# FFN weight rounding moved from a separate prologue phase into the attention slots of the first batch, with new staging buffers, load queue and engine split

A Trainium2 kernel in raw Bass, reviewed for correctness before it was run.

## The reference

~~~python
import numpy as np
import jax
import jax.numpy as jnp
def _softmax(x, axis=-1):
    return jax.nn.softmax(x, axis=axis)
def _gelu(x):
    return jax.nn.gelu(x, approximate=True)
def _silu(x):
    return jax.nn.silu(x)
def _sigmoid(x):
    return jax.nn.sigmoid(x)
def _layernorm(x, axis=-1, eps=1e-05):
    m = jnp.mean(x, axis=axis, keepdims=True)
    v = jnp.var(x, axis=axis, keepdims=True)
    return (x - m) / jnp.sqrt(v + eps)
def _scatter_add(tgt, idx, src, axis=0):
    return tgt.at[idx].add(src)
def _segment_sum(src, seg, n):
    return jax.ops.segment_sum(src, seg, n)
kernel_name = 'mk_flamingo_gated_d1_seqx_r4_00dab9'
def setup_inputs(seed: int=0):
    np.random.seed(seed)
    _w = jnp.asarray
    def _rec_inputs():
        import jax
        import jax.numpy as jnp
        _rk = jax.random.key(seed)
        x = 7.22e-05 + 1 * jax.random.normal(jax.random.fold_in(_rk, 1), (4, 512, 512), jnp.float32)
        _lenS = 512 - jax.random.randint(jax.random.fold_in(_rk, 7), (4,), 0, max(1, 512 // 4) + 1, jnp.int32)
        _lenS2 = 512 - jax.random.randint(jax.random.fold_in(_rk, 8), (4,), 0, max(1, 512 // 4) + 1, jnp.int32)
        _ctx_512P = jax.random.normal(jax.random.fold_in(_rk, 11), (4, 16, 128), jnp.float32)
        _ctx_512c = jax.random.dirichlet(jax.random.fold_in(_rk, 511), 0.3 * jnp.ones((16,), jnp.float32), (4, 512))
        _ctx_512t = jnp.einsum('bsk,bkd->bsd', _ctx_512c, _ctx_512P)
        _ctx_512t = _ctx_512t * jax.lax.rsqrt(jnp.mean(jnp.square(_ctx_512t)) + 1e-12) * 0.953939
        ctx_512 = -0.000514642 + 1.00011 * (_ctx_512t + 0.3 * jax.random.normal(jax.random.fold_in(_rk, 611), (4, 512, 128), jnp.float32))
        _g = jax.random.normal(jax.random.fold_in(_rk, 9001), (2, 1), jnp.float32)
        _g = jnp.sign(_g) * jnp.maximum(jnp.abs(_g), 1.0) + (_g == 0) * 1.0
        g_xattn = _g[0]
        g_ffn = _g[1]
        return (x, ctx_512, g_xattn, g_ffn)
    x, ctx_512, g_xattn, g_ffn = _rec_inputs()
    def _L0_xattn_setup():
        import jax, jax.numpy as jnp
        import numpy as np
        B, S, H, NH, L = (2, 512, 512, 16, 128)
        HD = H // NH
        key = jax.random.key(seed)
        k1, k2, k3, k4, k5 = jax.random.split(key, 5)
        scale = 0.02
        return {'q': jax.random.normal(k1, (B, S, H), dtype=jnp.float32), 'latent_kv': jax.random.normal(k2, (B, S, L), dtype=jnp.float32), 'Wq': jax.random.normal(k3, (H, H), dtype=jnp.float32) * scale, 'Wkv_expand': jax.random.normal(k4, (2 * H, L), dtype=jnp.float32) * scale, 'Wout': jax.random.normal(k5, (H, H), dtype=jnp.float32) * scale}
    _L0_xattn_all = _L0_xattn_setup()
    _L0_xattn_in = {k: v for k, v in _L0_xattn_all.items() if k in ('Wq', 'Wkv_expand', 'Wout')}
    del _L0_xattn_all
    def _L0_ffn_setup():
        import jax, jax.numpy as jnp
        import numpy as np
        BF16 = jnp.bfloat16
        E4M3 = jnp.float8_e4m3fn
        FEATURES = 512
        HIDDEN = 2048
        B, S = (4, 512)
        def _qdot(x, w, out_dtype=BF16):
            return jnp.dot(x.astype(E4M3), w.astype(E4M3), preferred_element_type=out_dtype)
        key = jax.random.key(seed)
        k1, k2, k3 = jax.random.split(key, 3)
        x = jax.random.normal(k1, (B, S, FEATURES), dtype=BF16)
        w_gating = jax.random.normal(k2, (2, FEATURES, HIDDEN), dtype=jnp.float32) / np.sqrt(FEATURES)
        w_linear = jax.random.normal(k3, (HIDDEN, FEATURES), dtype=jnp.float32) / np.sqrt(HIDDEN)
        return {'x': x, 'w_gating': w_gating, 'w_linear': w_linear}
    _L0_ffn_all = _L0_ffn_setup()
    _L0_ffn_in = {k: v for k, v in _L0_ffn_all.items() if k in ('w_gating', 'w_linear')}
    del _L0_ffn_all
    return {'x': x, 'ctx_512': ctx_512, 'g_xattn': g_xattn, 'g_ffn': g_ffn, 'L0_xattn_Wq': _L0_xattn_in['Wq'], 'L0_xattn_Wkv_expand': _L0_xattn_in['Wkv_expand'], 'L0_xattn_Wout': _L0_xattn_in['Wout'], 'L0_ffn_w_gating': _L0_ffn_in['w_gating'], 'L0_ffn_w_linear': _L0_ffn_in['w_linear']}
def reference(x, ctx_512, g_xattn, g_ffn, L0_xattn_Wq, L0_xattn_Wkv_expand, L0_xattn_Wout, L0_ffn_w_gating, L0_ffn_w_linear):
    import jax
    import jax.numpy as jnp
    def _L0_xattn_ref(q, latent_kv, Wq, Wkv_expand, Wout):
        import jax, jax.numpy as jnp
        import numpy as np
        B, S, H, NH, L = (2, 512, 512, 16, 128)
        HD = H // NH
        b, sq, _ = q.shape
        sk = latent_kv.shape[1]
        qp = q @ Wq.T
        kv = latent_kv @ Wkv_expand.T
        k, v = jnp.split(kv, 2, axis=-1)
        qh = qp.reshape(b, sq, NH, HD).transpose(0, 2, 1, 3)
        kh = k.reshape(b, sk, NH, HD).transpose(0, 2, 1, 3)
        vh = v.reshape(b, sk, NH, HD).transpose(0, 2, 1, 3)
        inv_sqrt_d = 1.0 / jnp.sqrt(jnp.float32(HD))
        scores = jnp.einsum('bhqd,bhkd->bhqk', qh, kh) * inv_sqrt_d
        causal = jnp.tril(jnp.ones((sq, sk), dtype=bool))
        scores = jnp.where(causal, scores, jnp.finfo(scores.dtype).min)
        attn = jax.nn.softmax(scores, axis=-1)
        out = jnp.einsum('bhqk,bhkd->bhqd', attn, vh)
        out = out.transpose(0, 2, 1, 3).reshape(b, sq, H)
        return out @ Wout.T
    def _L0_ffn_ref(x, w_gating, w_linear):
        import jax, jax.numpy as jnp
        import numpy as np
        BF16 = jnp.bfloat16
        E4M3 = jnp.float8_e4m3fn
        FEATURES = 512
        HIDDEN = 2048
        B, S = (4, 512)
        def _qdot(x, w, out_dtype=BF16):
            return jnp.dot(x.astype(E4M3), w.astype(E4M3), preferred_element_type=out_dtype)
        ff_gate = _qdot(x, w_gating[0])
        gate_value = jax.nn.gelu(ff_gate)
        ff1 = _qdot(x, w_gating[1])
        activations = gate_value * ff1
        outputs = _qdot(activations, w_linear)
        return outputs
    x = x + jnp.tanh(g_xattn[0]) * _L0_xattn_ref(_layernorm(x, axis=-1), ctx_512, L0_xattn_Wq, L0_xattn_Wkv_expand, L0_xattn_Wout)
    x = x + jnp.tanh(g_ffn[0]) * _L0_ffn_ref(_layernorm(x, axis=-1), L0_ffn_w_gating, L0_ffn_w_linear)
    return x
_drawn_inputs = setup_inputs
def setup_inputs(seed=0):
    import zlib
    import numpy as np
    out = dict(_drawn_inputs(seed))
    spreads = {}
    factors = {'L0_xattn_Wq': 13.393}
    for name, (base, spread) in spreads.items():
        noise = np.random.default_rng([zlib.crc32(name.encode()), seed]).standard_normal(out[name].shape)
        drawn = base * np.exp(spread * noise) if base else spread * noise
        out[name] = jnp.asarray(drawn.astype(out[name].dtype))
    for name, factor in factors.items():
        out[name] = (out[name] * factor).astype(out[name].dtype)
    return out
~~~

## The kernel before

This version passed the check below.

Parts that the change does not touch are left out, as marked.

~~~python
from contextlib import ExitStack
from itertools import count
import concourse.bass as bass
from concourse import mybir
F32 = mybir.dt.float32
F32R = mybir.dt.float32r
F16 = mybir.dt.float16
BF16 = mybir.dt.bfloat16
FP8 = mybir.dt.float8e4
U16 = mybir.dt.uint16
ALU = mybir.AluOpType
ACT = mybir.ActivationFunctionType
AX = mybir.AxisListType
P = 128
HEADS_IN_GROUP = 4
HD = P // HEADS_IN_GROUP
PARTS = 3 * HD
STACK = PARTS + 2
W_SCALE = -(2.0**-20)
A_SCALE = 2.0**-8
EPS = 1e-5
MASKED = -1.0e30
LEAST_MAGIC = 1.5 * 2.0**-6
BITS_MAGIC = 1.5 * 2.0**30
SLOT = "K Q S00 S01 S10 M0 S11 M1 V0 M2 S20 M3 S21 M4 V1 M5 S30 M6 S31 M7 V2 M8 M9 M10 M11 T V3".split()
# ... lines 26 to 28 left out
def flamingo_layer(nc, x, ctxT, g_xattn, g_ffn, wqT, wkvT, woT, w_gating, w_linear, out):
    B, S, D = x.shape
    L = ctxT.shape[1]
    F = w_linear.shape[0]
    TT = S // P
    KD = D // P
    GROUPS = D // P
    FT = F // P
    SCALE = float(HD) ** -0.5
    assert L == P and S == 512 and D == 512 and TT == 4 and GROUPS == 4
    MAX_UNITS = [(q, h, 2) for q in (0, 1) for h in (0, 2)] + [(q, h, 1) for q in (2, 3) for h in range(4)]
    NM = len(MAX_UNITS)
    FULL_RATE = 256
    def number(n, g):
        return GROUPS * n + g
    def stack_turn(n, g):
        return 2 * n + g // 2 + 1
    pieces = [("gating", i, k) for i in range(2) for k in range(KD)] + [("linear", j, 0) for j in range(FT // 4)]
    with ExitStack() as stack:
        def sb(name, shape, dt):
            return stack.enter_context(nc.sbuf_tensor(name, shape, dt))
        def sem(name):
            return stack.enter_context(nc.semaphore(name))
        wq_hi, wq_lo = (sb(f"wq_{s}", [P, KD, D], F32R) for s in ("hi", "lo"))
        wkv_hi, wkv_lo = (sb(f"wkv_{s}", [P, 2 * D], F32R) for s in ("hi", "lo"))
        wo_hi, wo_lo = (sb(f"wo_{s}", [P, KD, D], F32R) for s in ("hi", "lo"))
        w_up = sb("w_up", [P, KD, 2, F], BF16)
# ... lines 56 to 70 left out
                 big[:, 2048:2048 + 1536].rearrange("p (h q) -> p h q", h=4)]
        row_max = sb("row_max", [P, TT * HEADS_IN_GROUP], F32)
        neg_hi, neg_lo = (sb(f"neg_{s}", [TT * HEADS_IN_GROUP, P], F32R) for s in ("hi", "lo"))
        att = sb("att", [P, S], F32)
        attT_hi, attT_lo = (sb(f"attT_{s}", [P, GROUPS, S], F32R) for s in ("hi", "lo"))
        h2T = att[:, :].bitcast(FP8).rearrange("p (k t) -> p k t", k=KD)
        aT = big[:, :].bitcast(F16).rearrange("p (j t) -> p j t", j=FT)
        q_part = [sb(f"q_part_{s}", [P, S], F32R) for s in ("hi", "lo")]
        gelu, y_bf = ([half[:, 256 * i:256 * i + 256].bitcast(BF16) for i in range(2)] for half in q_part)
        w_raw = [big[:, 512 * i:512 * i + 512] for i in range(8)]
        w_magic = gelu + y_bf
        ident = sb("ident", [P, P], F32)
        ident_bf = sb("ident_bf", [P, P], BF16)
        mask_bf = sb("mask_bf", [P, P], BF16)
        ones = sb("ones", [P, HD], F32)
        gate_raw = sb("gate_raw", [P, 2], F32)
        gate = sb("gate", [P, 2], F32)
        stats = sb("stats", [P, 2, 6], F32)
        moments = sb("moments", [P, 2, 2], F32)
        rstd = sb("rstd", [P, 2], F32)
        table_loader = sb("table_loader", [P, 2], F32)
        minus_half = sb("minus_half", [P, 1], F32)
        psum = [stack.enter_context(nc.psum_tensor(f"scoresT{i}", [P, 2, 512], F32)) for i in range(2)]
        work = [stack.enter_context(nc.psum_tensor(f"work{i}", [P, 512], F32)) for i in range(2)]
        ps_att = stack.enter_context(nc.psum_tensor("ps_att", [P, 512], F32))
        ps_sum = stack.enter_context(nc.psum_tensor("ps_sum", [P, 512], F32))
        ps_h2T = [ps_att, ps_sum]
        consts_ready = sem("consts_ready")
        const_step = sem("const_step")
        ones_ready = sem("ones_ready")
        gates_in = sem("gates_in")
        gates_ready = sem("gates_ready")
        wq_in, wkv_in, wo_in = sem("wq_in"), sem("wkv_in"), sem("wo_in")
        w_hi_ready = sem("w_hi_ready")
        w_lo_ready = sem("w_lo_ready")
        piece_in = [sem(f"piece_in{i}") for i in range(2)]
        magic_step = sem("magic_step")
        magic_ready = sem("magic_ready")
        scaled_ready = sem("scaled_ready")
        conv_step_dve = sem("conv_step_dve")
        conv_step_pool = sem("conv_step_pool")
        conv_dve = sem("conv_dve")
        conv_pool = sem("conv_pool")
        x_in = [sem(f"x_in{i}") for i in range(2)]
        x_res_in = sem("x_res_in")
# ... lines 116 to 135 left out
        held_values = count()
        def wait_apart(queue, semaphore, value):
            if not isinstance(value, int):
                with queue.register(f"{semaphore.name}_{next(held_values)}") as held:
                    queue.reg_mov(held, value)
                    queue.wait_ge(consts_ready, 3)
                    queue.wait_ge(semaphore, held)
                return
            queue.wait_ge(consts_ready, 3)
            queue.wait_ge(semaphore, value)
        def round_chunk(engine, queue, c, step, done):
            kind, a, k = pieces[c // 4]
            if kind == "gating":
                dst = w_up[:, k, a, 512 * (c % 4):512 * (c % 4) + 512]
            else:
                dst = w_down[:, 4 * a + c % 4, :]
            engine.tensor_tensor(w_raw[c % 8], w_magic[c % 4], w_raw[c % 8], ALU.add).then_inc(step, 1)
            queue.wait_ge(step, c // 2 + 1)
            engine.tensor_tensor(dst, w_magic[c % 4], w_raw[c % 8], ALU.subtract).then_inc(done, 1)
        @block.sync
        def _(sp):
            def load_x_tile(n, tt):
                sp.dma_start(x_tile[tt % 2][:, :],
                             x[bass.ds(n, 1), P * tt:P * tt + P, :].rearrange("a p d -> (a p) d")
                             ).then_inc(x_in[tt % 2], 16)
            def load_ctx(n):
                sp.dma_start(ctx_raw[:, :], ctxT[bass.ds(n, 1), :, :].rearrange("a p s -> (a p) s")
                             ).then_inc(ctx_in, 16)
            def load_x_res(n):
                sp.dma_start(x_res[:, :, :], x[bass.ds(n, 1), :, :].rearrange("a (t p) d -> (a p) t d", p=P)
                             ).then_inc(x_res_in, 16)
            def to_stack(dst, part, src, done):
                sp.dma_start(dst[HD * part:HD * part + HD, :, :].bitcast(F32), src[:, :].bitcast(F32)
                             ).then_inc(done, 16)
            def stack_keys(n, g):
                dst, done = k_stack[g % 2], k_stacked[g % 2]
                sp.wait_ge(k_hi_ready, number(n, g) + 1)
                to_stack(dst, 0, k_part[0], done)
                to_stack(dst, 1, k_part[0], done)
                sp.wait_ge(k_lo_ready, number(n, g) + 1)
                to_stack(dst, 2, k_part[1], done)
            def stack_queries(n, g):
                dst, done = q_stack[g % 2], q_stacked[g % 2]
                sp.wait_ge(q_hi_ready, number(n, g) + 1)
                to_stack(dst, 0, q_part[0], done)
                to_stack(dst, 2, q_part[0], done)
                sp.wait_ge(q_lo_ready, number(n, g) + 1)
                to_stack(dst, 1, q_part[1], done)
            def stack_rows(n, g):
                for i, part in enumerate((neg_hi, neg_lo)):
                    sp.wait_ge(neg_ready, 2 * number(n, g) + 1 + i)
                    sp.dma_start(q_stack[g % 2][PARTS + i:PARTS + i + 1, :, :].bitcast(F32), part[:, :].bitcast(F32)
                                 ).then_inc(rows_stacked[g % 2], 16)
            def load_piece(i):
                kind, a, k = pieces[i]
                if i >= 2:
                    sp.wait_ge(conv_dve, 2 * (i - 1))
                    sp.wait_ge(conv_pool, 2 * (i - 1))
                half = big[:, 2048 * (i % 2):2048 * (i % 2) + 2048]
                if kind == "gating":
                    sp.dma_start(half, w_gating[a, P * k:P * k + P, :]).then_inc(piece_in[i % 2], 16)
                else:
                    sp.dma_start(half.rearrange("p (j d) -> p j d", j=4),
                                 w_linear[4 * P * a:4 * P * a + 4 * P, :].rearrange("(j p) d -> p j d", p=P)
                                 ).then_inc(piece_in[i % 2], 16)
            load_x_tile(0, 0)
            load_x_tile(0, 1)
            load_ctx(0)
            sp.dma_start(wkv_raw, wkvT[:, :]).then_inc(wkv_in, 16)
            sp.dma_start(wq_raw.rearrange("p (k o) -> p k o", k=KD), wqT.rearrange("(k p) o -> p k o", p=P)
                         ).then_inc(wq_in, 16)
            for i, g_in in enumerate((g_xattn, g_ffn)):
                sp.dma_start(gate_raw[:, i:i + 1], g_in.rearrange("(o a) -> o a", o=1).broadcast_to([P, 1])
                             ).then_inc(gates_in, 16)
            for tt in (2, 3):
                sp.wait_ge(h1T_ps, tt - 1)
                load_x_tile(0, tt)
            sp.dma_start(wo_raw.rearrange("p (k o) -> p k o", k=KD), woT.rearrange("(k p) o -> p k o", p=P)
                         ).then_inc(wo_in, 16)
            load_piece(0)
            load_piece(1)
            for g in range(2):
                stack_keys(0, g)
                stack_queries(0, g)
                if g == 0:
                    stack_rows(0, 0)
            for i in range(2, len(pieces)):
                load_piece(i)
            def batch(n, last):
                wait_apart(sp, out_stored, 64 * n)
                load_x_res(n)
                if not last:
                    sp.wait_ge(h2T_ps, TT * n)
                    load_x_tile(n + 1, 0)
                    load_x_tile(n + 1, 1)
                    sp.wait_ge(ctx_lo_ready, n + 1)
                    load_ctx(n + 1)
                for g in range(GROUPS):
                    if g == 1 and not last:
                        for tt in (2, 3):
                            sp.wait_ge(h1T_ps, TT * (n + 1) + tt - 1)
                            load_x_tile(n + 1, tt)
                    if g < 2 or not last:
                        wait_apart(sp, scores_ps, 8 * number(n, g + 1))
                        stack_keys(n, g + 2)
                        stack_queries(n, g + 2)
                    if g < 3 or not last:
                        stack_rows(n, g + 1)
                for tt in range(TT):
                    sp.wait_ge(out_ready, TT * n + tt + 1)
                    sp.dma_start(out[bass.ds(n, 1), P * tt:P * tt + P, :].rearrange("a p d -> (a p) d"),
                                 x_res[:, tt, :]).then_inc(out_stored, 16)
            batch(0, False)
            with sp.Fori(1, B - 1) as n:
                batch(n, False)
            batch(B - 1, True)
            sp.wait_ge(out_stored, 64 * B)
        @block.tensor
        def _(pe):
            def three_products(dst, pairs, first=True, final=True):
                terms = [(a, b) for s_hi, s_lo, m_hi, m_lo in pairs for a, b in
                         ((s_hi, m_hi), (s_hi, m_lo), (s_lo, m_hi))]
# ... lines 258 to 267 left out
            def project_keys(n, g):
                if g % GROUPS == 0:
                    pe.wait_ge(ctx_hi_ready, n + g // GROUPS + 1)
                    pe.wait_ge(ctx_lo_ready, n + g // GROUPS + 1)
                f = slice(P * (g % GROUPS), P * (g % GROUPS) + P)
                three_products(work[0][:, :], [(wkv_hi[:, f], wkv_lo[:, f], ctx_hi[:, :], ctx_lo[:, :])]
                               ).then_inc(k_ps, 1)
            def project_queries(n, g):
                if g % GROUPS == 0:
                    pe.wait_ge(hT_hi_ready, TT * (n + g // GROUPS + 1))
                    pe.wait_ge(hT_lo_ready, TT * (n + g // GROUPS + 1))
                f = slice(P * (g % GROUPS), P * (g % GROUPS) + P)
                three_products(work[1][:, :], [(wq_hi[:, k, f], wq_lo[:, k, f], hT_hi[:, k, :], hT_lo[:, k, :])
                                               for k in range(KD)]).then_inc(q_ps, 1)
            def project_values(n, tt):
                t = slice(P * tt, P * tt + P)
# ... lines 284 to 374 left out
            def slot(n, g, order):
                for what in order:
# ... lines 377 to 412 left out
                    elif kind == "Q":
                        if g == 0:
                            pe.wait_ge(q_lo_ready, number(n, 2))
                        elif g == 2:
                            pe.wait_ge(hT_lo_ready, TT * (n + 1) + 4)
# ... lines 418 to 431 left out
            pe.wait_ge(w_hi_ready, 1)
            pe.wait_ge(w_lo_ready, 1)
            pe.wait_ge(hT_lo_ready, 3)
            project_keys(0, 0)
            pe.wait_ge(w_hi_ready, 2)
            pe.wait_ge(w_lo_ready, 2)
            pe.wait_ge(hT_lo_ready, 4)
            project_queries(0, 0)
            for tt in range(TT):
                if tt == 0:
                    pe.wait_ge(k_lo_ready, 1)
                elif tt == 1:
                    pe.wait_ge(q_lo_ready, 1)
                else:
                    pe.wait_ge(v_ready, tt - 1)
                project_values(0, tt)
            for u in range(NM):
                if u < 2:
                    pe.wait_ge(v_ready, 3 + u)
                max_unit(0, 0, u)
            transpose_max(0, 0)
            project_keys(0, 1)
            pe.wait_ge(neg_ready, 2)
            project_queries(0, 1)
            pe.wait_ge(conv_dve, 2 * len(pieces))
            pe.wait_ge(conv_pool, 2 * len(pieces))
            pe.wait_ge(w_hi_ready, 3)
            pe.wait_ge(w_lo_ready, 3)
            def batch(n, last):
                slot(n, 0, SLOT)
                slot(n, 1, SLOT if last else SLOT_1)
                slot(n, 2, [s for s in SLOT if s not in ("K", "Q")] if last else SLOT_2)
                slot(n, 3, [s for s in SLOT_3 if s[0] in "SV"] if last else SLOT_3)
                for tt in range(2):
                    if not last:
# ... lines 467 to 473 left out
                    pe.wait_ge(x2_ready, TT * n + tt - 1)
                    project_out(n, tt, range(GROUPS))
                    transpose_h2(n, tt - 2)
                if not last:
                    for tt in (2, 3):
                        pe.wait_ge(x2_ready, TT * n + tt + 1)
                        project_values(n + 1, tt)
                transpose_h2(n, 2)
                transpose_h2(n, 3)
                for j in range(FT):
                    up(n, j)
                for tt in range(TT):
                    if tt >= 2:
                        pe.wait_ge(y_ready, TT * n + tt - 1)
                    elif not last:
                        pe.wait_ge(v_ready, TT * (n + 1) + 3 + tt)
                    down(n, tt)
            batch(0, False)
            with pe.Fori(1, B - 1) as n:
# ... lines 493 to 495 left out
        def _(act):
            def copy(dst, src, done):
                nc.scalar.activation(dst, src, ACT.Copy).then_inc(done, 1)
            def split_ctx(n):
                act.wait_ge(ctx_in, 16 * (n + 1))
                copy(ctx_hi[:, :], ctx_raw[:, :], ctx_hi_ready)
            def hT_tile(n, tt):
                act.wait_ge(h1T_ps, TT * n + tt + 1)
                copy(hT_hi[:, :, P * tt:P * tt + P], work[tt % 2][:, :].rearrange("p (k t) -> p k t", k=KD),
                     hT_hi_ready)
            def keys_hi(n, g):
                act.wait_ge(k_ps, number(n, g) + 1)
                if g >= 1:
                    act.wait_ge(k_stacked[(g - 1) % 2], 48 * stack_turn(n, g - 1))
                copy(k_part[0][:, :], work[0][:, :], k_hi_ready)
            def queries_hi(n, g):
                act.wait_ge(q_ps, number(n, g) + 1)
                if g >= 1:
                    act.wait_ge(q_stacked[(g - 1) % 2], 48 * stack_turn(n, g - 1))
                if g == 2:
                    act.wait_ge(out_ready, TT * n)
                copy(q_part[0][:, :], work[1][:, :], q_hi_ready)
            def values_tile(n, tt):
                act.wait_ge(v_ps, TT * n + tt + 1)
                copy(values[:, tt, :], work[tt % 2][:, :], v_ready)
            def exp_unit(n, g, kt, pair):
                act.wait_ge(scores_ps, 8 * number(n, g) + 2 * kt + pair + 1)
                if kt >= 2 and pair == 0:
                    act.wait_ge(pv_done, TT * number(n, g) + kt - 1)
                q = S - P * kt
                nc.scalar.activation(probs[kt % 2][:, 2 * pair:2 * pair + 2, 0:q], psum[pair][:, :, P * kt:S],
                                     ACT.Exp, scale=SCALE).then_inc(exp_ready, 1)
            def attT_part(n, g):
                act.wait_ge(att_ready, number(n, g) + 1)
                copy(attT_hi[:, g, :], att[:, :], attT_hi_ready)
            def h2T_tile(n, tt):
                wait_apart(act, h2T_ps, TT * n + tt + 1)
                nc.scalar.activation(h2T[:, :, P * tt:P * tt + P], ps_h2T[tt % 2][:, :].rearrange("p (k t) -> p k t", k=KD),
                                     ACT.Copy, saturate=False).then_inc(h2T_ready, 1)
            def slot(n, g, last):
                if g == 2 and not last:
                    hT_tile(n + 1, 2)
                    hT_tile(n + 1, 3)
                if g < 2 or not last:
                    keys_hi(n, g + 2)
                if g < 2 or (g == 3 and not last):
                    queries_hi(n, g + 2)
                for kt in range(TT):
                    for pair in range(2):
                        exp_unit(n, g, kt, pair)
                    if kt == 0 and g == 2 and not last:
                        queries_hi(n, g + 2)
                    if kt == 0 and g == 1 and not last:
                        hT_tile(n + 1, 0)
                        hT_tile(n + 1, 1)
                    if kt == 0 and g >= 1:
                        attT_part(n, g - 1)
                    if kt == 1 and g == 1 and not last:
                        act.wait_ge(k_ps, number(n, 4))
                        split_ctx(n + 1)
            act.wait_ge(wkv_in, 16)
            copy(wkv_hi[:, :], wkv_raw, w_hi_ready)
            split_ctx(0)
            act.wait_ge(wq_in, 16)
            copy(wq_hi[:, :, :].rearrange("p k o -> p (k o)"), wq_raw, w_hi_ready)
            act.wait_ge(gates_in, 32)
            nc.scalar.activation(gate[:, :], gate_raw[:, :], ACT.Tanh).then_inc(gates_ready, 1)
            for tt in range(TT):
                hT_tile(0, tt)
            keys_hi(0, 0)
            queries_hi(0, 0)
            act.wait_ge(wo_in, 16)
            copy(wo_hi[:, :, :].rearrange("p k o -> p (k o)"), wo_raw, w_hi_ready)
            for tt in range(TT):
                values_tile(0, tt)
            keys_hi(0, 1)
            queries_hi(0, 1)
            for c in range(4 * len(pieces)):
                act.wait_ge(magic_ready, c + 1)
                nc.scalar.activation(w_raw[c % 8], w_raw[c % 8], ACT.Copy, scale=-W_SCALE).then_inc(scaled_ready, 1)
            def batch(n, last):
                for g in range(GROUPS):
                    slot(n, g, last)
                if not last:
                    values_tile(n + 1, 0)
                    values_tile(n + 1, 1)
                nc.scalar.activation(table_loader[:, 0:1], gate[:, 0:1], ACT.Gelu_apprx_tanh)
                attT_part(n, GROUPS - 1)
                h2T_tile(n, 0)
# ... lines 585 to 590 left out
                for j in range(FT):
                    if j == 0 and not last:
                        wait_apart(act, q_stacked[1], 48 * stack_turn(n, 5))
                    act.wait_ge(gate_ps, FT * n + j + 1)
                    if j >= 2:
                        act.wait_ge(act_ready, 2 * (FT * n + j - 2) + 1)
                    nc.scalar.activation(gelu[j % 2], psum[0][:, j % 2, :], ACT.Gelu_apprx_tanh,
                                         scale=1.0 / W_SCALE).then_inc(gelu_ready, 1)
                nc.scalar.activation(table_loader[:, 1:2], gate[:, 0:1], ACT.Exp)
                for tt in range(TT):
                    act.wait_ge(y_ps, TT * n + tt + 1)
                    if tt >= 2:
                        act.wait_ge(out_ready, TT * n + tt - 1)
                    nc.scalar.activation(y_bf[tt % 2], work[tt % 2][:, :], ACT.Copy,
                                         scale=1.0 / (W_SCALE * A_SCALE)).then_inc(y_ready, 1)
            batch(0, False)
            with act.Fori(1, B - 1) as n:
# ... lines 608 to 610 left out
        def _(dve):
            def subtract(dst, a, b, done):
                nc.vector.tensor_tensor(dst, a, b, ALU.subtract).then_inc(done, 1)
            def statistics(src, i, made, before):
                nc.vector.bn_stats(stats[:, i, :], src).then_inc(made, 1)
                wait_apart(dve, made, 2 * before + 1)
                nc.vector.bn_aggr(moments[:, i, :], stats[:, i, :]).then_inc(made, 1)
            def normal(src, dst, i, rstd_made, done, before):
# ... lines 619 to 637 left out
            def max_unit(n, g, u):
# ... lines 639 to 641 left out
                if u == 0 and not (isinstance(n, int) and n == 0 and g == 0):
                    dve.wait_ge(maxT_ps, number(n, g))
                dve.wait_ge(max_ps, NM * number(n, g) + u + 1)
                nc.vector.reduce_max(row_max[:, :].rearrange("p (h t) -> p h t", t=TT)[:, h0:h0 + count, tt],
                                     work[u % 2][:, 0:count * width].rearrange("p (h k) -> p h k", h=count)[:, :, 0:keys],
                                     AX.X).then_inc(max_ready, 1)
            def negated_max(n, g):
                src = work[1][0:TT * HEADS_IN_GROUP, 0:P]
                dve.wait_ge(maxT_ps, number(n, g) + 1)
                if not (isinstance(n, int) and n == 0 and g == 0):
                    dve.wait_ge(rows_stacked[(g - 1) % 2], 32 * stack_turn(n, g - 1))
                nc.vector.tensor_scalar(neg_hi[:, :], src, -1.0, None, ALU.mult).then_inc(neg_ready, 1)
                dve.wait_ge(neg_ready, 2 * number(n, g) + 1)
                nc.vector.scalar_tensor_tensor(out=neg_lo[:, :], in0=src, scalar=-1.0, in1=neg_hi[:, :].bitcast(F32),
                                               op0=ALU.mult, op1=ALU.subtract).then_inc(neg_ready, 1)
            def divide(n, g):
                dve.wait_ge(pv_done, TT * number(n, g) + TT)
                dve.wait_ge(attT_lo_ready, number(n, g))
                nc.vector.reciprocal(att[:, :], ps_sum[:, :]).then_inc(inverse_ready, 1)
                dve.wait_ge(inverse_ready, number(n, g) + 1)
                nc.vector.tensor_tensor(att[:, :], ps_att[:, :], att[:, :], ALU.mult).then_inc(att_ready, 1)
            def add_attention(n, tt):
                if tt == 0:
                    dve.wait_ge(x_res_in, 16 * (n + 1))
                dve.wait_ge(proj_ps, TT * n + tt + 1)
                nc.vector.scalar_tensor_tensor(out=x_res[:, tt, :], in0=work[tt % 2][:, :], scalar=gate[:, 0:1],
                                               in1=x_res[:, tt, :], op0=ALU.mult, op1=ALU.add).then_inc(x2_ready, 1)
            def statistics_2(n, tt):
                dve.wait_ge(x2_ready, TT * n + tt + 1)
# ... lines 671 to 675 left out
            def activations(n, j):
                dve.wait_ge(ff1_ps, FT * n + j + 1)
                dve.wait_ge(gelu_ready, FT * n + j + 1)
                nc.vector.scalar_tensor_tensor(out=aT[:, j, :], in0=psum[1][:, j % 2, :], scalar=A_SCALE / W_SCALE,
                                               in1=gelu[j % 2], op0=ALU.mult, op1=ALU.mult).then_inc(act_ready, 1)
                dve.wait_ge(act_ready, 2 * (FT * n + j) + 1)
                bits = aT[:, j, :].bitcast(U16)
                nc.vector.tensor_scalar(bits, bits, BITS_MAGIC, BITS_MAGIC, ALU.add, ALU.subtract
                                        ).then_inc(act_ready, 1)
            def convert_chunk(c):
                dve.wait_ge(scaled_ready, c + 1)
                round_chunk(nc.vector, dve, c, conv_step_dve, conv_dve)
            for i in range(2):
                nc.vector.memset(k_stack[i][PARTS:PARTS + 2, :, :].bitcast(F32), 1.0).then_inc(ones_ready, 1)
            for tt in (0, 1):
                statistics_1(0, tt)
            for tt in (0, 1):
                normal_1(0, tt)
            dve.wait_ge(w_hi_ready, 1)
            subtract(wkv_lo[:, :], wkv_raw, wkv_hi[:, :].bitcast(F32), w_lo_ready)
            hT_low(0, 0)
# ... lines 697 to 704 left out
            hT_low(0, 2)
            hT_low(0, 3)
            keys_low(0, 0)
            queries_low(0, 0)
            dve.wait_ge(w_hi_ready, 3)
            subtract(wo_lo[:, :, :].rearrange("p k o -> p (k o)"), wo_raw,
                     wo_hi[:, :, :].rearrange("p k o -> p (k o)").bitcast(F32), w_lo_ready)
            for u in range(NM):
                max_unit(0, 0, u)
            negated_max(0, 0)
            keys_low(0, 1)
            queries_low(0, 1)
            dve.wait_ge(q_lo_ready, 2)
            dve.wait_ge(q_stacked[1], 48)
            for c in range(4 * len(pieces) + 1):
                if c < 4 * len(pieces):
                    dve.wait_ge(piece_in[c // 4 % 2], 16 * (c // 8 + 1))
                    if c >= 4:
                        dve.wait_ge(*((conv_dve, c // 2 - 1) if c % 2 == 0 else (conv_pool, c // 2 - 1)))
                    nc.vector.tensor_scalar(w_magic[c % 4].bitcast(U16), w_raw[c % 8].bitcast(U16)[:, 1::2],
                                            0x7F80, 0x40, ALU.bitwise_and, ALU.bitwise_or).then_inc(magic_step, 1)
                    dve.wait_ge(magic_step, c + 1)
                    nc.vector.tensor_scalar(w_magic[c % 4], w_magic[c % 4], LEAST_MAGIC, None, ALU.max
                                            ).then_inc(magic_ready, 1)
                if c % 2 == 1:
                    convert_chunk(c - 1)
            def slot(n, g, last):
                prepare = g < 2 and not last
                if g == 2 and not last:
                    hT_low(n + 1, 2)
                    hT_low(n + 1, 3)
                if g < 2 or not last:
                    keys_low(n, g + 2)
                    queries_low(n, g + 2)
                if g == 1 and not last:
                    hT_low(n + 1, 0)
                    hT_low(n + 1, 1)
                for u in range(NM):
                    if g < 3 or not last:
                        max_unit(n, g + 1, u)
                    for i, u_stats, u_normal in ((0, 2, 5), (1, 6, 9)):
                        if u == u_stats and prepare:
                            statistics_1(n + 1, 2 * g + i)
                        elif u == u_normal and prepare:
                            normal_1(n + 1, 2 * g + i)
                if g < 3 or not last:
                    negated_max(n, g + 1)
                divide(n, g)
            def batch(n, last):
                for g in range(GROUPS):
# ... lines 755 to 774 left out
        def _(pool):
            def ctx_low(n):
                pool.wait_ge(ctx_hi_ready, n + 1)
                nc.gpsimd.tensor_tensor(ctx_lo[:, :], ctx_raw[:, :], ctx_hi[:, :].bitcast(F32), ALU.subtract
                                        ).then_inc(ctx_lo_ready, 1)
            def inverse_deviation(moments_made, rstd_made, n, tt):
                one = rstd[:, tt % 2:tt % 2 + 1]
                wait_apart(pool, moments_made, 2 * (TT * n + tt) + 2)
                nc.gpsimd.tensor_scalar(one, moments[:, tt % 2, 1:2], EPS, None, ALU.add).then_inc(rstd_made, 1)
                pool.wait_ge(rstd_made, 2 * (TT * n + tt) + 1)
                nc.gpsimd.tensor_tensor(one, one, minus_half[:, :], ALU.pow).then_inc(rstd_made, 1)
            def attT_low(n, g):
                pool.wait_ge(attT_hi_ready, number(n, g) + 1)
                nc.gpsimd.tensor_tensor(attT_lo[:, g, :], att[:, :], attT_hi[:, g, :].bitcast(F32), ALU.subtract
                                        ).then_inc(attT_lo_ready, 1)
            nc.gpsimd.memset(ident[:, :], 0.0).then_inc(const_step, 1)
            nc.gpsimd.memset(mask_bf[:, :], 0.0).then_inc(const_step, 1)
            nc.gpsimd.memset(ones[:, :], 1.0).then_inc(const_step, 1)
            nc.gpsimd.memset(minus_half[:, :], -0.5).then_inc(const_step, 1)
            pool.wait_ge(const_step, 4)
            nc.gpsimd.affine_select(out=ident[:, :], in_=ident[:, :], compare_op=ALU.not_equal, fill=1.0, base=0,
                                    pattern=[[-1, P]], channel_multiplier=1).then_inc(consts_ready, 1)
            nc.gpsimd.affine_select(out=mask_bf[:, :], in_=mask_bf[:, :], compare_op=ALU.is_ge, fill=MASKED, base=0,
                                    pattern=[[-1, P]], channel_multiplier=1).then_inc(consts_ready, 1)
            pool.wait_ge(consts_ready, 2)
            nc.gpsimd.tensor_copy(ident_bf[:, :], ident[:, :]).then_inc(consts_ready, 1)
            inverse_deviation(ln1_moments, ln1_rstd, 0, 0)
            inverse_deviation(ln1_moments, ln1_rstd, 0, 1)
            ctx_low(0)
            inverse_deviation(ln1_moments, ln1_rstd, 0, 2)
            inverse_deviation(ln1_moments, ln1_rstd, 0, 3)
            for c in range(1, 4 * len(pieces), 2):
                pool.wait_ge(scaled_ready, c + 1)
                round_chunk(nc.gpsimd, pool, c, conv_step_pool, conv_pool)
            def batch(n, last):
                for g in range(GROUPS):
                    for kt in range(TT):
                        wait_apart(pool, exp_ready, 8 * number(n, g) + 2 * kt + 2)
                        tile = probs[kt % 2][:, :, 0:P]
                        nc.gpsimd.affine_select(out=tile, in_=tile, compare_op=ALU.is_ge, fill=0.0, base=0,
                                                pattern=[[0, HEADS_IN_GROUP], [1, P]], channel_multiplier=-1
                                                ).then_inc(tri_ready, 1)
                        if kt == 0 and g >= 1:
                            attT_low(n, g - 1)
                        if g == 1 and kt == 1 and not last:
                            ctx_low(n + 1)
                        if g < 2 and kt in (1, 2) and not last:
                            inverse_deviation(ln1_moments, ln1_rstd, n + 1, 2 * g + kt - 1)
                attT_low(n, GROUPS - 1)
                for tt in range(TT):
                    inverse_deviation(ln2_moments, ln2_rstd, n, tt)
            batch(0, False)
            with pool.Fori(1, B - 1) as n:
                batch(n, False)
            batch(B - 1, True)
def kernel(x, ctx_512, g_xattn, g_ffn, L0_xattn_Wq, L0_xattn_Wkv_expand, L0_xattn_Wout, L0_ffn_w_gating,
# ... lines 831 to 853 left out
    for name, a in host.items():
        a = _np.ascontiguousarray(a)
        arrays[f"in_{name}_dram"] = a
        args.append(nc.dram_tensor(f"in_{name}_dram", a.shape, _mybir.dt.from_np(a.dtype), kind="ExternalInput").ap())
    shape = tuple(_np.asarray(x).shape)
    out = nc.dram_tensor("out_0_dram", shape, _mybir.dt.float32, kind="ExternalOutput").ap()
# ... lines 860 to 863 left out
~~~

## The change

The one-time rounding of the FFN weights used to hold up the first batch. The change cuts the weights into 48 chunks of 512 columns and ties each chunk to a max unit, so that the Vector, Scalar and Pool engines convert weights while the first batch's attention runs. Raw chunks are staged in the four rows of `x_res`, whose own load is postponed, and the magic constants sit in the unused tail of `big`. Pool converts two chunks in three, the Vector engine the third, and the Scalar queue prefetches two chunks ahead.

~~~diff
--- before.py
+++ after.py
@@ -42,9 +42,19 @@
     def number(n, g):
         return GROUPS * n + g
     def stack_turn(n, g):
         return 2 * n + g // 2 + 1
-    pieces = [("gating", i, k) for i in range(2) for k in range(KD)] + [("linear", j, 0) for j in range(FT // 4)]
+    chunks = [("gating", i, k, m) for k in (1, 2, 3, 0) for i in range(2) for m in range(F // 512)]
+    chunks += [("linear", j, 0, 0) for j in range(FT)]
+    NC = len(chunks)
+    chunk_after_unit = {(0, u): u - 4 for u in range(4, NM)}
+    for g in range(GROUPS):
+        chunk_after_unit.update({(g + 1, u): NM - 4 + (NM - 2) * g + u - 2 for u in range(2, NM)})
+    assert len(chunk_after_unit) == NC
+    def converted_by_dve(c):
+        return (c + 1) // 3
+    def is_dve_chunk(c):
+        return c % 3 == 2
     with ExitStack() as stack:
         def sb(name, shape, dt):
             return stack.enter_context(nc.sbuf_tensor(name, shape, dt))
         def sem(name):
@@ -76,10 +86,10 @@
         h2T = att[:, :].bitcast(FP8).rearrange("p (k t) -> p k t", k=KD)
         aT = big[:, :].bitcast(F16).rearrange("p (j t) -> p j t", j=FT)
         q_part = [sb(f"q_part_{s}", [P, S], F32R) for s in ("hi", "lo")]
         gelu, y_bf = ([half[:, 256 * i:256 * i + 256].bitcast(BF16) for i in range(2)] for half in q_part)
-        w_raw = [big[:, 512 * i:512 * i + 512] for i in range(8)]
-        w_magic = gelu + y_bf
+        w_raw = [x_res[:, i, :] for i in range(TT)]
+        w_magic = [big[:, 3584 + 256 * i:3584 + 256 * i + 256].bitcast(BF16) for i in range(2)]
         ident = sb("ident", [P, P], F32)
         ident_bf = sb("ident_bf", [P, P], BF16)
         mask_bf = sb("mask_bf", [P, P], BF16)
         ones = sb("ones", [P, HD], F32)
@@ -102,9 +112,9 @@
         gates_ready = sem("gates_ready")
         wq_in, wkv_in, wo_in = sem("wq_in"), sem("wkv_in"), sem("wo_in")
         w_hi_ready = sem("w_hi_ready")
         w_lo_ready = sem("w_lo_ready")
-        piece_in = [sem(f"piece_in{i}") for i in range(2)]
+        chunk_in = [sem(f"chunk_in{i}") for i in range(TT)]
         magic_step = sem("magic_step")
         magic_ready = sem("magic_ready")
         scaled_ready = sem("scaled_ready")
         conv_step_dve = sem("conv_step_dve")
@@ -143,16 +153,20 @@
                 return
             queue.wait_ge(consts_ready, 3)
             queue.wait_ge(semaphore, value)
         def round_chunk(engine, queue, c, step, done):
-            kind, a, k = pieces[c // 4]
-            if kind == "gating":
-                dst = w_up[:, k, a, 512 * (c % 4):512 * (c % 4) + 512]
-            else:
-                dst = w_down[:, 4 * a + c % 4, :]
-            engine.tensor_tensor(w_raw[c % 8], w_magic[c % 4], w_raw[c % 8], ALU.add).then_inc(step, 1)
-            queue.wait_ge(step, c // 2 + 1)
-            engine.tensor_tensor(dst, w_magic[c % 4], w_raw[c % 8], ALU.subtract).then_inc(done, 1)
+            kind, a, k, m = chunks[c]
+            dst = w_up[:, k, a, 512 * m:512 * m + 512] if kind == "gating" else w_down[:, a, :]
+            before = converted_by_dve(c) if is_dve_chunk(c) else c + 1 - converted_by_dve(c)
+            queue.wait_ge(scaled_ready, c + 1)
+            engine.tensor_tensor(w_raw[c % TT], w_magic[c % 2], w_raw[c % TT], ALU.add).then_inc(step, 1)
+            queue.wait_ge(step, before)
+            engine.tensor_tensor(dst, w_magic[c % 2], w_raw[c % TT], ALU.subtract).then_inc(done, 1)
+        def load_chunk(engine, c):
+            kind, a, k, m = chunks[c]
+            src = (w_gating[a, P * k:P * k + P, 512 * m:512 * m + 512] if kind == "gating"
+                   else w_linear[P * a:P * a + P, :])
+            engine.dma_start(w_raw[c % TT], src).then_inc(chunk_in[c % TT], 16)
         @block.sync
         def _(sp):
             def load_x_tile(n, tt):
                 sp.dma_start(x_tile[tt % 2][:, :],
@@ -185,20 +199,8 @@
                 for i, part in enumerate((neg_hi, neg_lo)):
                     sp.wait_ge(neg_ready, 2 * number(n, g) + 1 + i)
                     sp.dma_start(q_stack[g % 2][PARTS + i:PARTS + i + 1, :, :].bitcast(F32), part[:, :].bitcast(F32)
                                  ).then_inc(rows_stacked[g % 2], 16)
-            def load_piece(i):
-                kind, a, k = pieces[i]
-                if i >= 2:
-                    sp.wait_ge(conv_dve, 2 * (i - 1))
-                    sp.wait_ge(conv_pool, 2 * (i - 1))
-                half = big[:, 2048 * (i % 2):2048 * (i % 2) + 2048]
-                if kind == "gating":
-                    sp.dma_start(half, w_gating[a, P * k:P * k + P, :]).then_inc(piece_in[i % 2], 16)
-                else:
-                    sp.dma_start(half.rearrange("p (j d) -> p j d", j=4),
-                                 w_linear[4 * P * a:4 * P * a + 4 * P, :].rearrange("(j p) d -> p j d", p=P)
-                                 ).then_inc(piece_in[i % 2], 16)
             load_x_tile(0, 0)
             load_x_tile(0, 1)
             load_ctx(0)
             sp.dma_start(wkv_raw, wkvT[:, :]).then_inc(wkv_in, 16)
@@ -211,20 +213,20 @@
                 sp.wait_ge(h1T_ps, tt - 1)
                 load_x_tile(0, tt)
             sp.dma_start(wo_raw.rearrange("p (k o) -> p k o", k=KD), woT.rearrange("(k p) o -> p k o", p=P)
                          ).then_inc(wo_in, 16)
-            load_piece(0)
-            load_piece(1)
+            load_chunk(sp, 0)
+            load_chunk(sp, 1)
             for g in range(2):
                 stack_keys(0, g)
                 stack_queries(0, g)
                 if g == 0:
                     stack_rows(0, 0)
-            for i in range(2, len(pieces)):
-                load_piece(i)
             def batch(n, last):
-                wait_apart(sp, out_stored, 64 * n)
-                load_x_res(n)
+                first = isinstance(n, int) and n == 0
+                if not first:
+                    wait_apart(sp, out_stored, 64 * n)
+                    load_x_res(n)
                 if not last:
                     sp.wait_ge(h2T_ps, TT * n)
                     load_x_tile(n + 1, 0)
                     load_x_tile(n + 1, 1)
@@ -240,8 +242,12 @@
                         stack_keys(n, g + 2)
                         stack_queries(n, g + 2)
                     if g < 3 or not last:
                         stack_rows(n, g + 1)
+                if first:
+                    sp.wait_ge(conv_dve, converted_by_dve(NC - 1))
+                    sp.wait_ge(conv_pool, NC - converted_by_dve(NC - 1))
+                    load_x_res(n)
                 for tt in range(TT):
                     sp.wait_ge(out_ready, TT * n + tt + 1)
                     sp.dma_start(out[bass.ds(n, 1), P * tt:P * tt + P, :].rearrange("a p d -> (a p) d"),
                                  x_res[:, tt, :]).then_inc(out_stored, 16)
@@ -452,10 +458,8 @@
             transpose_max(0, 0)
             project_keys(0, 1)
             pe.wait_ge(neg_ready, 2)
             project_queries(0, 1)
-            pe.wait_ge(conv_dve, 2 * len(pieces))
-            pe.wait_ge(conv_pool, 2 * len(pieces))
             pe.wait_ge(w_hi_ready, 3)
             pe.wait_ge(w_lo_ready, 3)
             def batch(n, last):
                 slot(n, 0, SLOT)
@@ -479,8 +483,11 @@
                         pe.wait_ge(x2_ready, TT * n + tt + 1)
                         project_values(n + 1, tt)
                 transpose_h2(n, 2)
                 transpose_h2(n, 3)
+                if isinstance(n, int) and n == 0:
+                    pe.wait_ge(conv_dve, converted_by_dve(NC - 1))
+                    pe.wait_ge(conv_pool, NC - converted_by_dve(NC - 1))
                 for j in range(FT):
                     up(n, j)
                 for tt in range(TT):
                     if tt >= 2:
@@ -531,8 +538,23 @@
             def h2T_tile(n, tt):
                 wait_apart(act, h2T_ps, TT * n + tt + 1)
                 nc.scalar.activation(h2T[:, :, P * tt:P * tt + P], ps_h2T[tt % 2][:, :].rearrange("p (k t) -> p k t", k=KD),
                                      ACT.Copy, saturate=False).then_inc(h2T_ready, 1)
+            def scale_chunk(group, u):
+                if (group, u) not in chunk_after_unit:
+                    return
+                c = chunk_after_unit[group, u]
+                act.wait_ge(magic_ready, c + 1)
+                nc.scalar.activation(w_raw[c % TT], w_raw[c % TT], ACT.Copy, scale=-W_SCALE).then_inc(scaled_ready, 1)
+                if c + 2 < NC:
+                    if c >= 2:
+                        if is_dve_chunk(c - 2):
+                            act.wait_ge(conv_dve, converted_by_dve(c - 2))
+                        else:
+                            act.wait_ge(conv_pool, c - 1 - converted_by_dve(c - 2))
+                    load_chunk(nc.scalar, c + 2)
+            UNITS_AFTER = {(1, 0): (0,), (1, 1): (1, 2), (2, 0): (3,), (2, 1): (4, 5), (3, 0): (6,),
+                           (3, 1): range(7, NM)}
             def slot(n, g, last):
                 if g == 2 and not last:
                     hT_tile(n + 1, 2)
                     hT_tile(n + 1, 3)
@@ -542,8 +564,11 @@
                     queries_hi(n, g + 2)
                 for kt in range(TT):
                     for pair in range(2):
                         exp_unit(n, g, kt, pair)
+                        if isinstance(n, int) and n == 0 and kt >= 1:
+                            for u in UNITS_AFTER[kt, pair]:
+                                scale_chunk(g + 1, u)
                     if kt == 0 and g == 2 and not last:
                         queries_hi(n, g + 2)
                     if kt == 0 and g == 1 and not last:
                         hT_tile(n + 1, 0)
@@ -567,13 +592,12 @@
             act.wait_ge(wo_in, 16)
             copy(wo_hi[:, :, :].rearrange("p k o -> p (k o)"), wo_raw, w_hi_ready)
             for tt in range(TT):
                 values_tile(0, tt)
+            for u in range(NM):
+                scale_chunk(0, u)
             keys_hi(0, 1)
             queries_hi(0, 1)
-            for c in range(4 * len(pieces)):
-                act.wait_ge(magic_ready, c + 1)
-                nc.scalar.activation(w_raw[c % 8], w_raw[c % 8], ACT.Copy, scale=-W_SCALE).then_inc(scaled_ready, 1)
             def batch(n, last):
                 for g in range(GROUPS):
                     slot(n, g, last)
                 if not last:
@@ -681,11 +705,24 @@
                 dve.wait_ge(act_ready, 2 * (FT * n + j) + 1)
                 bits = aT[:, j, :].bitcast(U16)
                 nc.vector.tensor_scalar(bits, bits, BITS_MAGIC, BITS_MAGIC, ALU.add, ALU.subtract
                                         ).then_inc(act_ready, 1)
-            def convert_chunk(c):
-                dve.wait_ge(scaled_ready, c + 1)
-                round_chunk(nc.vector, dve, c, conv_step_dve, conv_dve)
+            def prepare_chunk(group, u):
+                if (group, u) not in chunk_after_unit:
+                    return
+                c = chunk_after_unit[group, u]
+                magic = w_magic[c % 2]
+                dve.wait_ge(chunk_in[c % TT], 16 * (c // TT + 1))
+                if c >= 2 and not is_dve_chunk(c - 2):
+                    dve.wait_ge(conv_pool, c - 1 - converted_by_dve(c - 2))
+                nc.vector.tensor_scalar(magic.bitcast(U16), w_raw[c % TT].bitcast(U16)[:, 1::2],
+                                        0x7F80, 0x40, ALU.bitwise_and, ALU.bitwise_or).then_inc(magic_step, 1)
+                dve.wait_ge(magic_step, c + 1)
+                nc.vector.tensor_scalar(magic, magic, LEAST_MAGIC, None, ALU.max).then_inc(magic_ready, 1)
+                if c >= 1 and is_dve_chunk(c - 1):
+                    round_chunk(nc.vector, dve, c - 1, conv_step_dve, conv_dve)
+                if c == NC - 1 and is_dve_chunk(c):
+                    round_chunk(nc.vector, dve, c, conv_step_dve, conv_dve)
             for i in range(2):
                 nc.vector.memset(k_stack[i][PARTS:PARTS + 2, :, :].bitcast(F32), 1.0).then_inc(ones_ready, 1)
             for tt in (0, 1):
                 statistics_1(0, tt)
@@ -710,25 +747,12 @@
             subtract(wo_lo[:, :, :].rearrange("p k o -> p (k o)"), wo_raw,
                      wo_hi[:, :, :].rearrange("p k o -> p (k o)").bitcast(F32), w_lo_ready)
             for u in range(NM):
                 max_unit(0, 0, u)
+                prepare_chunk(0, u)
             negated_max(0, 0)
             keys_low(0, 1)
             queries_low(0, 1)
-            dve.wait_ge(q_lo_ready, 2)
-            dve.wait_ge(q_stacked[1], 48)
-            for c in range(4 * len(pieces) + 1):
-                if c < 4 * len(pieces):
-                    dve.wait_ge(piece_in[c // 4 % 2], 16 * (c // 8 + 1))
-                    if c >= 4:
-                        dve.wait_ge(*((conv_dve, c // 2 - 1) if c % 2 == 0 else (conv_pool, c // 2 - 1)))
-                    nc.vector.tensor_scalar(w_magic[c % 4].bitcast(U16), w_raw[c % 8].bitcast(U16)[:, 1::2],
-                                            0x7F80, 0x40, ALU.bitwise_and, ALU.bitwise_or).then_inc(magic_step, 1)
-                    dve.wait_ge(magic_step, c + 1)
-                    nc.vector.tensor_scalar(w_magic[c % 4], w_magic[c % 4], LEAST_MAGIC, None, ALU.max
-                                            ).then_inc(magic_ready, 1)
-                if c % 2 == 1:
-                    convert_chunk(c - 1)
             def slot(n, g, last):
                 prepare = g < 2 and not last
                 if g == 2 and not last:
                     hT_low(n + 1, 2)
@@ -741,8 +765,10 @@
                     hT_low(n + 1, 1)
                 for u in range(NM):
                     if g < 3 or not last:
                         max_unit(n, g + 1, u)
+                    if isinstance(n, int) and n == 0:
+                        prepare_chunk(g + 1, u)
                     for i, u_stats, u_normal in ((0, 2, 5), (1, 6, 9)):
                         if u == u_stats and prepare:
                             statistics_1(n + 1, 2 * g + i)
                         elif u == u_normal and prepare:
@@ -802,11 +828,14 @@
             inverse_deviation(ln1_moments, ln1_rstd, 0, 1)
             ctx_low(0)
             inverse_deviation(ln1_moments, ln1_rstd, 0, 2)
             inverse_deviation(ln1_moments, ln1_rstd, 0, 3)
-            for c in range(1, 4 * len(pieces), 2):
-                pool.wait_ge(scaled_ready, c + 1)
-                round_chunk(nc.gpsimd, pool, c, conv_step_pool, conv_pool)
+            def convert_chunks(group, units):
+                for u in units:
+                    if (group, u) in chunk_after_unit and not is_dve_chunk(chunk_after_unit[group, u]):
+                        round_chunk(nc.gpsimd, pool, chunk_after_unit[group, u], conv_step_pool, conv_pool)
+            pool.wait_ge(w_lo_ready, 3)
+            convert_chunks(0, range(NM))
             def batch(n, last):
                 for g in range(GROUPS):
                     for kt in range(TT):
                         wait_apart(pool, exp_ready, 8 * number(n, g) + 2 * kt + 2)
@@ -815,8 +844,10 @@
                                                 pattern=[[0, HEADS_IN_GROUP], [1, P]], channel_multiplier=-1
                                                 ).then_inc(tri_ready, 1)
                         if kt == 0 and g >= 1:
                             attT_low(n, g - 1)
+                        if isinstance(n, int) and n == 0:
+                            convert_chunks(g + 1, ((0, 1), (2, 3, 4), (5, 6, 7), range(8, NM))[kt])
                         if g == 1 and kt == 1 and not last:
                             ctx_low(n + 1)
                         if g < 2 and kt in (1, 2) and not last:
                             inverse_deviation(ln1_moments, ln1_rstd, n + 1, 2 * g + kt - 1)
~~~

## The check

The check is the build for the chip, then a run in the instruction-level simulator with its race detector on. The run must end, and the outputs must be finite and agree with the reference within bounds. The ways it can end:

A. it passes
B. a data race: two accesses to the same memory (SBUF, PSUM or DRAM) that nothing orders, a PSUM bank conflict among them
C. a semaphore race: a wait that different increments can meet, or an increment or clear that is not ordered with a wait and can change what the wait sees
D. deadlock or hang: instructions wait on each other for ever, whether the build finds the cycle, the simulator stops, or the run times out
E. NaN or inf turns up in an output or on the way
F. wrong values: finite, but they differ from the reference by more than the check allows
G. a read of memory that was never written or still holds another tile's data, or an access out of bounds
H. the build refuses the kernel: no space, an operand or instruction that the hardware rules do not allow, or a check of the builder such as low-precision accumulation
I. the chip stops the program with an error

## The review, before the run

**Schedule.** `NM` is 12. Group 0 maps units 4..11 to chunks 0..7. Groups 1..4 map units 2..11 to 8..17, 18..27, 28..37 and 38..47. That is 48 = `NC`, visited in ascending order on all three engines. `UNITS_AFTER` covers units 0..11 once, and so do Pool's four tuples.

**Counts.** `converted_by_dve(c)` = (c+1)//3 counts the chunks with c%3 == 2 up to c. The totals are 16 for DVE and 32 for Pool, which match the final waits on SP and PE. For chunk 5, the wait on chunk 3 is `conv_pool >= 4-1 = 3`, for Pool chunks 0, 1 and 3. `before` in `round_chunk` is right for both engines.

**`w_raw` (= `x_res`).** Chunk c+2 reuses the slot of c-2. `scale_chunk(c)` waits for that chunk's `conv_*` before `load_chunk(nc.scalar, c + 2)`. The scale itself waits for `magic_ready`, which follows the DVE's read.
- Chunks 0..3 go to four fresh slots.
- `chunk_in[c % TT]` never has two DMAs in flight, because chunk c is issued only after chunk c-4 is converted. This avoids the shared-semaphore hazard in the Trainium skill's DMA page.
- The postponed `load_x_res(0)` waits for 16 and 32, and `add_attention` waits for `x_res_in`.

**`w_magic`.** `probs[1]` ends at 2048+1536 = 3584, so the two 256-word buffers fit exactly in 3584..4095. `aT` rows 14 and 15 cover them later, but `up` comes after PE's two conv waits, and `activations` after `ff1_ps`. A Pool reader of chunk c-2 is waited for. A DVE reader is ordered with the next magic write by program order alone. This is write-after-read on an in-order engine. The hazard that the skill's VectorE page measures is read-after-write, and every such pair here has a wait (`magic_step`, `step`).

**Raw projection weights.** If they share `w_up` or `w_down`, Pool's `pool.wait_ge(w_lo_ready, 3)` comes after every read of them. DVE reaches the chunks after its last subtract.

**Deadlock.** The new coupling makes ACT wait inside a slot for DVE max units.
- In `SLOT`, M2 precedes S20, M3 sits between S20 and S21, M4 and M5 precede S30, M6 sits before S31, and M7 to M11 follow S31. `UNITS_AFTER` waits at exactly these points.
- Pool at kt=1 issues its mask, then converts its share of units 2..4. Unit 4 is scaled after S21, which needs no later Pool work.
- `normal_1` at unit 5 needs Pool's `inverse_deviation` at kt=1. That follows Pool's share of units 2..4, already prepared by DVE.
- `normal_1` at unit 9 needs the inverse at kt=2. It follows Pool's share of units 5..7, and unit 9's chunk itself needs unit 7.
- In group 1, `ctx_low` needs `split_ctx`, which ACT reaches after unit 2.
- The last chunk, 47, is a DVE chunk with its own branch. SP finishes the stack copies before waiting for conversion, so nothing upstream needs `x_res`.

**Removed waits.** PE no longer stalls before batch 0. `project_queries(0,2)` still has `q_lo_ready >= number(n, 2)` = 2. SP reloads `x_tile` for batch 1 after `q_lo_ready` 2, which lies behind the transposes of batch 0. The old waits on `q_part` go because magic no longer lives there.

**Indices and numerics.** Source and destination agree: `w_gating[a, P*k.., 512*m..]` to `w_up[:, k, a, 512*m..]`, and `w_linear[P*a..]` to `w_down[:, a, :]`. Magic is taken before scaling, and the add and subtract are unchanged. Both new buffers are written before they are read.

**Least trust.** The DVE-only reuse of `w_magic` when `is_dve_chunk(c - 2)` deserves the least, since the old code waited on `conv_dve` there. Next come the M and S order in the slot lists not shown and the aliases of `x_res` not shown. The visible uses fit a plain tensor and lists derived from `SLOT`.

Chances: A 0.72, B 0.13, C 0.02, D 0.07, E 0.01, F 0.02, G 0.01, H 0.02, I 0.00.

Forecast: A.

## The result

The version failed with a data race.

~~~text
RaceCondition: Single-core race (core 0)
WRITE(big) without proper synchronization with prior op READ(big) which is DVE instruction #41, but this WRITE is only synchronized with DVE instructions through #40.
Prior Instruction I-4692 : DVE TensorTensor wait:S[conv_step_dve]>=1 out=[dt.bfloat16@w_up_set+5120:[[16384, 128], [1, 512]]] in=[dt.bfloat16@big_set+7168:[[8192, 128], [1, 512]], dt.float32@x_res_set+1024:[[2048, 128], [1, 512]]] op=AluOpType.subtract  update:S[conv_dve]++1
Current Instruction I-4696 : DVE TensorScalarPtr wait:S[chunk_in0]>=32 out=[dt.uint16@big_set+7168:[[8192, 128], [1, 512]]] in=[dt.uint16@x_res_set+1:[[4096, 128], [2, 512]], 32640, 64] op0=AluOpType.bitwise_and reverse0=False op1=AluOpType.bitwise_or reverse1=False apply_transpose=False is_tensor_scalar_addr=False is_scalar_tensor_tensor=False is_tensor_tensor_scan=False negate_second_output=False  update:S[magic_step]++1
~~~

## The repair

A later version passed the same check. Against the failing version:

~~~diff
--- before.py
+++ after.py
@@ -706,19 +706,21 @@
                 bits = aT[:, j, :].bitcast(U16)
                 nc.vector.tensor_scalar(bits, bits, BITS_MAGIC, BITS_MAGIC, ALU.add, ALU.subtract
                                         ).then_inc(act_ready, 1)
             def prepare_chunk(group, u):
                 if (group, u) not in chunk_after_unit:
                     return
                 c = chunk_after_unit[group, u]
                 magic = w_magic[c % 2]
                 dve.wait_ge(chunk_in[c % TT], 16 * (c // TT + 1))
-                if c >= 2 and not is_dve_chunk(c - 2):
+                if c >= 2 and is_dve_chunk(c - 2):
+                    dve.wait_ge(conv_dve, converted_by_dve(c - 2))
+                elif c >= 2:
                     dve.wait_ge(conv_pool, c - 1 - converted_by_dve(c - 2))
                 nc.vector.tensor_scalar(magic.bitcast(U16), w_raw[c % TT].bitcast(U16)[:, 1::2],
                                         0x7F80, 0x40, ALU.bitwise_and, ALU.bitwise_or).then_inc(magic_step, 1)
                 dve.wait_ge(magic_step, c + 1)
                 nc.vector.tensor_scalar(magic, magic, LEAST_MAGIC, None, ALU.max).then_inc(magic_ready, 1)
                 if c >= 1 and is_dve_chunk(c - 1):
                     round_chunk(nc.vector, dve, c - 1, conv_step_dve, conv_dve)
                 if c == NC - 1 and is_dve_chunk(c):
                     round_chunk(nc.vector, dve, c, conv_step_dve, conv_dve)
~~~

## Why

**The fault.** `prepare_chunk` rewrites `w_magic[c % 2]`, which chunk c-2 used, and waits for the last reader only if that reader is Pool:

`if c >= 2 and not is_dve_chunk(c - 2):`

When chunk c-2 belongs to the Vector engine, `prepare_chunk` has no wait for its final subtract before the rewrite.

**Matching the message to chunks.** The prior instruction writes `w_up_set+5120`. With F = 2048, that offset is 4096 (k = 1) plus 1024 (m = 2, a = 0). This is chunk 2, `("gating", 0, 1, 2)`, the first with c % 3 == 2. Its inputs fit: `big_set+7168` in bfloat16 is word 3584, that is `w_magic[0]`, and `x_res_set+1024` is `w_raw[2]`. Its wait `conv_step_dve>=1` equals `converted_by_dve(2)`.

The current instruction waits for `chunk_in0>=32`, which is `16 * (c // TT + 1)` with c = 4. It writes the same `w_magic[0]`.

**Order of events on the Vector queue.**
1. Unit 7 of group 0 runs `prepare_chunk` for chunk 3. This ends with `round_chunk` for chunk 2: the add, the wait on `conv_step_dve`, then the subtract (#41), which increments `conv_dve`.
2. Unit 8 runs its `reduce_max`.
3. `prepare_chunk` for chunk 4 waits for `chunk_in0`, skips the branch because `is_dve_chunk(2)` is true, and issues the bitwise write.

The subtract's own wait proves the add complete, and the add is the Vector instruction just before it. This fits "only synchronized with DVE instructions through #40".

The DMA wait does not carry the missing order. Chunk 4 is loaded from `scale_chunk` for chunk 2, which waits for `conv_pool` to reach 1 (chunk 0). It does not wait for chunk 2's subtract. The detector does not take queue order alone as ordering this read before the later write.

**What the change dropped.** The passing version had `(conv_dve, c // 2 - 1) if c % 2 == 0`. With four magic buffers, that value is exactly the count after chunk c-4, so the Vector queue waited for its own earlier subtract. The rewrite kept only the Pool half.

**The repair.** The added branch, `dve.wait_ge(conv_dve, converted_by_dve(c - 2))`, supplies the edge. For c = 4 it waits for 1, which is the `S[conv_dve]++1` attached to #41. It cannot deadlock, because `round_chunk` for chunk c-2 is issued inside `prepare_chunk` for chunk c-1, earlier on the same queue. It is a real completion wait on the reader, so it cures the reported race and does not hide it. The `elif` branch is the former Pool wait, unchanged. The repair has no other lines, and the later version passed.

**Not settled.** Chunks 2, 5, …, 44 each have a successor c+2 with the same missing wait, which makes 15 places. The run names only the first. Some later ones may be ordered by other Vector waits in between, such as the `neg_ready` wait in `negated_max` before chunk 28.

## On a chip

Harm on a chip is not shown. The Trainium skill's "VectorE: DVE Perf Modes" page measures stale data for a same-engine read after a write, and says one intervening Vector op removes it; it gives no measurement for a write after a read. Here the queue is in order and the code places unit 8's `reduce_max` between the two instructions, so harm seems unlikely, though no run shown here settles it.

## The review in hindsight

The review found the exact place and closed it wrongly. Its step reads: "A DVE reader is ordered with the next magic write by program order alone. This is write-after-read on an in-order engine." It then argued that the measured hazard is read-after-write. That argument concerns what silicon has been seen to do. The check was the simulator's race detector, and it was assumed without evidence that the detector accepts queue order for such a pair.

The removed lines held the counter-evidence. The old `dve.wait_ge` on `(conv_dve, c // 2 - 1)` stood on the Vector queue and waited for a semaphore that only Vector subtracts increment. Its count, for even c, is chunk c-4's subtract, the previous reader of `w_magic[c % 4]`. The pair of accesses that wait can be seen to order is this same-engine write-after-read. Its absence from `prepare_chunk`, while the Pool twin survived, should have weighed much more in the forecast.

The review noticed this, "since the old code waited on `conv_dve` there", yet gave B only 0.13. Its arithmetic for the chunk schedule and the other counts was not contradicted by the run.

## What to carry to other kernels

When buffer reuse is rewritten and work is redistributed between engines, list every reader of the old contents and find a completion wait for each, including readers on the engine that overwrites the buffer. In this check, program order on one engine did not order a read before a later write. If the passing version waited on an engine's own semaphore, work out which pair of accesses that wait ordered before accepting its removal.
